# A change to a kernel

A Trainium2 kernel in raw Bass. Each change is traced through the code before it is run; then its result is given, and at the end why.

## The inputs

From the reference program:

~~~python
kernel_name = 'mk_sandwich_d2_jaxref_r8_bc1ee3'
~~~

The reference program's inputs, by name, type and shape:

~~~text
L0_attn_x: float32 [16, 256, 128]
L0_attn_Wq: float32 [128, 128]
L0_attn_Wk1: float32 [128, 128]
L0_attn_Wk2: float32 [128, 128]
L0_attn_Wv: float32 [128, 128]
L0_attn_Wo: float32 [128, 128]
L0_attn_lambda_logit: float32 [16]
L0_ffn_wqkv: float32 [2, 128, 1536]
L0_ffn_q_scale: float32 [2, 64]
L0_ffn_k_scale: float32 [2, 64]
L0_ffn_wo: float32 [2, 512, 128]
L0_ffn_ln_g: float32 [2, 128]
L0_ffn_ln_b: float32 [2, 128]
L0_ffn_w1: float32 [2, 128, 682]
L0_ffn_b1: float32 [2, 682]
L0_ffn_w2: float32 [2, 341, 128]
L0_ffn_b2: float32 [2, 128]
L1_attn_A: float32 [32, 32]
L1_attn_Bm: float32 [32, 32]
L1_attn_C: float32 [128, 32]
L1_attn_D: float32 [128]
L1_attn_W_in: float32 [32, 128]
L1_attn_b_in: float32 [32]
L1_ffn_router_w: float32 [8, 128]
L1_ffn_w_gate: float32 [8, 128, 256]
L1_ffn_w_up: float32 [8, 128, 256]
L1_ffn_w_down: float32 [8, 256, 128]
~~~

## The kernel

This version passes the check below. Parts that the changes do not touch are left out, as marked.

~~~python
import numpy as np
import concourse.bass as bass
from concourse import mybir
from contextlib import ExitStack
FP32 = mybir.dt.float32
BF16 = mybir.dt.bfloat16
ALU = mybir.AluOpType
ACT = mybir.ActivationFunctionType
AX = mybir.AxisListType
P = 128
D = 128
BATCH = 16
T = 256
# ... lines 14 to 16 left out
class Signal:
    opened = []
    def __init__(self, sem, per, base=0):
        self.sem, self.per, self.base = sem, per, base + 1
        self.opened.append(self)
    def early(self, k):
        return k + 1
    def at(self, pair, half, k):
        return pair * (2 * self.per) + (half * self.per + k + self.base)
class Chain(Signal):
    def __init__(self, sem, per, base=0):
# ... lines 28 to 30 left out
        self.eng, self.pair, self.half, self.k = eng, pair, half, 0
# ... lines 32 to 39 left out
    def last(self):
        self.wait(self.k)
    def end(self):
        assert self.k == self.per, f"{self.k} raises a batch, not {self.per}"
def open_signals(eng):
    for signal in Signal.opened:
# ... lines 46 to 51 stand in the diff
CHAIN_B = 6
CHAIN_F = 2
CHAIN_M, CHAIN_M_PRE = 13, 10
def differential_attention(nc, X, consts, weights, load_later):
    H, HD = 16, 8
    GH = 4
    SCALE = HD ** -0.5
    ident, identb, causal, neglam = (consts[k] for k in ("ident", "identb", "causal", "neglam"))
    place, wq, wk, wv, wo = (weights[k] for k in ("place", "wq_rows", "wk_rows", "Wv", "Wo"))
    minus_half = consts["minus_half"]
# ... lines 62 to 68 stand in the diff
        vp = sb("vp", [P, 2, QT, H, 32])
        xn = sb("xn", [P, QT, D])
        xnT = sb("xnT", [P, T])
        st = sb("st", [P, 2, QT, 6])
        mv = sb("mv", [P, 2, QT, 2])
        rs = sb("rs", [P, 2, QT])
        nm = sb("nm", [P, 2, 2, 2])
        Z = sb("Z", [P, 2, H, 2, 2])
        E = sb("E", [P, 2, 2, 384])
        rz = sb("rz", [P, 2, 2])
        cf = sb("cf", [P, 2, 2])
        d = sb("d", [P, 2, 384])
        den = sb("den", [P, 2, H])
# ... lines 82 to 88 stand in the diff
        y = sb("y", [P, QT, D])
        yn = sb("yn", [P, QT, D])
        psS = ps("psS", [P, 2, 2, 512])
        psT = ps("psT", [P, 2, 512])
        psO = ps("psO", [P, T])
        psM = ps("psM", [P, 512])
        E_OT0, E_OT1, E_ONT, E_Y, P_XNT, P_Q, P_K, P_V = range(8)
        USES, PRE = 8, 4
        misc_full = Signal(sem("misc_full"), USES, PRE)
        misc_free = Signal(sem("misc_free"), USES, PRE)
        scored = Signal(sem("scored"), H)
        maxed = Signal(sem("maxed"), H)
        exped = Signal(sem("exped"), H, 2)
# ... lines 102 to 108 stand in the diff
        var_ready = Signal(sem("var_ready"), 2, 1)
        rs_ready = Signal(sem("rs_ready"), 2, 1)
# ... lines 111 to 116 stand in the diff
        def x_of(pair, half):
            return X[:, bass.ds((pair * 2 + (half + 1)) * QT, QT), :]
        @block.sync
        def _(sp):
            open_signals(sp)
# ... lines 122 to 151 stand in the diff
            def maxima(pair, half, h, t):
                s = h % 2
                if t == 0:
                    dve.wait_ge(scored.sem, scored.at(pair, half, h + 1))
# ... lines 156 to 159 left out
            def inverse(pair, half, h):
                s, p = h % 2, half % 2
                dve.wait_ge(exped.sem, exped.at(pair, half, h + 1))
                return own.mark(dve.reciprocal(rz[:, s, :], Z[:, p, h, :, 1]))
            def coefficient(pair, half, h, k):
                s, p = h % 2, half % 2
                own.wait(k)
                return own.mark(dve.scalar_tensor_tensor(out=cf[:, s, :], in0=Z[:, p, h, :, 0],
                                                         scalar=neglam[:, h:h + 1], in1=rz[:, s, :],
                                                         op0=ALU.mult, op1=ALU.mult))
            def mix(pair, half, h, k):
                s = h % 2
                dve.wait_ge(turned.sem, turned.at(pair, half, h - 1))
                own.wait(k)
                for t, c0, c1 in ((0, 0, P), (1, P, 384)):
                    ins = dve.scalar_tensor_tensor(out=d[:, s, c0:c1], in0=E[:, s, 1, c0:c1],
                                                   scalar=cf[:, s, t:t + 1], in1=E[:, s, 0, c0:c1],
                                                   op0=ALU.mult, op1=ALU.add)
                ins.then_inc(mixed.sem, 1)
# ... lines 179 to 197 left out
            def floored(pair, half, t):
                q = (half - 1) % 2
                dve.wait_ge(misc_full.sem, misc_full.at(pair, half, E_OT0 + t + 1))
                ins = dve.scalar_tensor_tensor(out=floor[:, t, :], in0=Z[:, q, :, t, 0], scalar=1e-6,
                                               in1=heads(t)[:, :, HD], op0=ALU.mult, op1=ALU.max)
                if t == 0:
                    own.mark(ins)
                else:
                    ins.then_inc(den_ready.sem, 1)
            def denominators(pair, half, t):
                if t == 0:
                    own.last()
                else:
                    dve.wait_ge(den_ready.sem, den_ready.at(pair, half, 1))
                own.mark(dve.reciprocal(den[:, t, :], floor[:, t, :]))
            def normalise_o(t):
                own.last()
                dve.tensor_tensor(On[:, t, :].rearrange("p (h e) -> p h e", e=HD), heads(t)[:, :, 0:HD],
                                  den[:, t, :].unsqueeze(2).broadcast_to([P, H, HD]), ALU.mult)\
                   .then_inc(misc_free.sem, 1)
            def normalise_y(pair, half, k):
                dve.wait_ge(rs_ready.sem, rs_ready.at(pair, half, k))
                for t in range(QT):
                    own.mark(dve.tensor_scalar(yn[:, t, :], y[:, t, :], mv[:, 1, t, 0:1], rs[:, 1, t:t + 1],
                                               ALU.subtract, ALU.mult))
            def residual(pair, half):
                own.last()
# ... lines 225 to 231 stand in the diff
            aggregate(0)
            guard(0)
            own.restart(own.k)
            assert own.k == 4
            dve.wait_ge(rs_ready.sem, rs_ready.early(1))
            normalise_x(x_of(0, 0))
            for t in range(QT):
                maxima(0, 0, 0, t)
            with dve.Fori(0, LAST) as pair:
                for half in range(2):
# ... lines 242 to 258 stand in the diff
                            aggregate(0)
                        if s == 6:
                            guard(0)
                        if s == 7:
# ... lines 263 to 278 stand in the diff
            for t in range(QT):
                floored(LAST, 0, t)
                denominators(LAST, 0, t)
                normalise_o(t)
            dve.wait_ge(misc_free.sem, misc_free.at(LAST, 0, E_Y + 1))
# ... lines 284 to 286 left out
            normalise_y(LAST, 0, 1)
            residual(LAST, 0)
        @block.scalar
        def _(act):
            def exps(pair, half, h, first=False):
                s, p = h % 2, half % 2
                act.wait_ge(maxed.sem, maxed.at(pair, half, h + 1))
                act.wait_ge(mixed.sem, mixed.at(pair, half, h - 1))
                if h == 0:
                    act.wait_ge(den_ready.sem, den_ready.at(pair, half, 0))
                for t, c0, c1 in ((0, 0, P), (1, P, 384)):
                    for m in range(2):
                        ins = act.activation(E[:, s, m, c0:c1], psS[:, s, m, c0:c1], ACT.Exp,
                                             bias=nm[:, s, t, m:m + 1], accum_out=Z[:, p, h, t, m:m + 1])
                ins.then_inc(exped.sem, 1)
            def evac_d(pair, half, h):
# ... lines 303 to 312 stand in the diff
            def copy(dst, src, full, scale=1.0):
                act.wait_ge(misc_full.sem, full)
                act.activation(dst, src, ACT.Copy, scale=scale).then_inc(misc_free.sem, 1)
            def prepare(use, p, full):
                if use == P_XNT:
                    copy(xnT[:, :], psM[:, 0:T], full)
                elif use == P_Q:
                    copy(qT[:, :, :], psM[:, :].rearrange("p (a t) -> p a t", a=2), full, SCALE)
                elif use == P_K:
                    copy(kT[:, p, :, :], psM[:, :].rearrange("p (a t) -> p a t", a=2), full)
# ... lines 323 to 330 stand in the diff
            exps(0, 0, 0)
            with act.Fori(0, LAST) as pair:
# ... lines 333 to 346 stand in the diff
                                act.wait_ge(scored.sem, scored.at(pair, half, 0))
                            if use == P_V:
# ... lines 349 to 359 stand in the diff
            copy(y[:, :, :], psM[:, T:512].rearrange("p (t n) -> p t n", t=QT), misc_full.at(LAST, 0, E_Y + 1))
        @block.tensor
        def _(pe):
            def scores(pair, half, h):
                s, p = h % 2, half % 2
                pe.wait_ge(exped.sem, exped.at(pair, half, h - 1))
                pe.wait_ge(qm_ready.sem, qm_ready.at(pair, half, h // 2 + 1))
                a, r, j = h // 8, h % 8 // 2, h % 2
                for t, c0, c1 in ((0, 0, P), (1, P, 384)):
                    for m in range(2):
                        rows = slice(32 * (2 * j + m), 32 * (2 * j + m) + 32)
                        pe.matmul(psS[:, s, m, c0:c1], qm[rows, p, a, r, t * P:(t + 1) * P],
                                  kT[rows, p, a, 0:c1 - c0], start=(t == 0), stop=False)
# ... lines 373 to 376 left out
                ins.then_inc(scored.sem, 1)
            def turn(pair, half, h):
                s = h % 2
                pe.wait_ge(mixed.sem, mixed.at(pair, half, h + 1))
                pe.wait_ge(evaced.sem, evaced.at(pair, half, h - 1))
# ... lines 382 to 402 stand in the diff
                if use in (E_OT0, E_OT1):
                    t = use - E_OT0
                    for g in range(H // GH):
                        ins = pe.transpose(psM[:, g * P:(g + 1) * P], OT[:, g, t * P:(t + 1) * P], ident[:, :])
                elif use == E_ONT:
                    for t in range(QT):
                        ins = pe.transpose(lo[:, t * P:(t + 1) * P], On[:, t, :], ident[:, :])
                elif use == E_Y:
# ... lines 411 to 413 left out
                elif use == P_XNT:
                    for t in range(QT):
                        ins = pe.transpose(lo[:, t * P:(t + 1) * P], xn[:, t, :], ident[:, :])
                elif use == P_Q:
                    for a in range(2):
                        ins = pe.matmul((lo, hi)[a], wq[:, a, :], xnT[:, :], start=True, stop=True)
                elif use == P_K:
                    for a in range(2):
                        ins = pe.matmul((lo, hi)[a], wk[:, a, :], xnT[:, :], start=True, stop=True)
                else:
                    for t in range(QT):
# ... lines 425 to 446 stand in the diff
                                pe.wait_ge(otmoved.sem, otmoved.at(pair, half, 0))
                            if use == P_XNT:
# ... lines 449 to 455 stand in the diff
class Layernorms:
    G = 4
    def __init__(self, nc, ctx, name, src, minus_half):
        sem = lambda n: nc.alloc_semaphore(name + n)
# ... lines 460 to 485 left out
    def shifts(self, dve, g):
        dve.wait_ge(self.rs_ready, g + 1)
        dve.scalar_tensor_tensor(out=self.shift[:, g], in0=self.mv[:, g % 2, :, 0], scalar=-1.0, in1=self.rs[:, g],
                                 op0=ALU.mult, op1=ALU.mult).then_inc(self.shift_ready, 1)
# ... lines 490 to 515 left out
def add_normalised(nc, name, X, F, minus_half):
    with ExitStack() as ctx:
# ... lines 518 to 520 left out
        applied, added = nc.alloc_semaphore(name + "applied"), nc.alloc_semaphore(name + "added")
# ... lines 522 to 551 left out
def window_attention(nc, name, F, consts, w):
    H, HD = 8, 64
    NP = H // 2
    W = H * HD
    NW = T // 64
# ... lines 557 to 561 left out
    with ExitStack() as ctx:
        sb = lambda n, shape, dt=FP32: ctx.enter_context(nc.sbuf_tensor(name + n, shape, dt))
        ps = lambda n, shape: ctx.enter_context(nc.psum_tensor(name + n, shape, FP32))
        sem = lambda n: nc.alloc_semaphore(name + n)
# ... lines 566 to 573 left out
        qm = sb("qm", [P, 2, NP, NW, 2, 64])
# ... lines 575 to 577 left out
        Z = sb("Z", [P, 2, NW])
# ... lines 579 to 581 left out
        dT = sb("dT", [P, 2, NW, 2, 64])
        OT = sb("OT", [P, 2, NP, T])
        psQ = ps("psQ", [P, 2 * W])
        psS = ps("psS", [P, 2, 512])
        psT = ps("psT", [P, 512])
        psO = ps("psO", [P, T])
        psM = ps("psM", [P, 2, 512])
        U_TQ0, U_TK0, U_V0, U_TQ1, U_TK1, U_WO, U_V2, U_HT = range(8)
        USES, PRE = 8, 9
# ... lines 591 to 594 left out
        misc_free = Signal(sem("misc_free"), USES, PRE)
# ... lines 596 to 600 left out
        summed = Signal(sem("summed"), QT, 2 * QT)
        qk_ready = Signal(sem("qk_ready"), QT, 2 * QT)
        scored = Signal(sem("scored"), NP)
        maxed = Signal(sem("maxed"), NP)
        exped = Signal(sem("exped"), NP, 2)
        mixed = Signal(sem("mixed"), NP, 2)
        turned = Signal(sem("turned"), NP, 2)
        evaced = Signal(sem("evaced"), NP, 2)
        pved = Signal(sem("pved"), NP, 2)
# ... lines 610 to 612 left out
        zeroed = sem("zeroed")
# ... lines 614 to 616 left out
        LAST = BATCH // 2
# ... lines 618 to 620 left out
        def _(sp):
# ... lines 622 to 626 left out
            sp.wait_ge(misc_free.sem, misc_free.early(3))
            move_v(0)
            with sp.Fori(0, LAST) as pair:
                for half in range(2):
                    sp.wait_ge(misc_free.sem, misc_free.at(pair, half, U_V2 + 1))
                    move_v(1 - half)
            sp.wait_ge(v_moved[0], 32 * (LAST + 1))
            sp.wait_ge(v_moved[1], 32 * LAST)
        @block.gpsimd
        def _(pool):
            def stage(pair, half):
                pool.tensor_copy(staged[:, :, :], f_of(pair, half)).then_inc(stage_full.sem, 1)
            def root_norms(pair, half, t):
                pool.wait_ge(ss_ready.sem, ss_ready.at(pair, half, t + 1))
                pool.tensor_tensor(rn[:, t, :], ss[:, t, :], minus_half[:, 0:2 * H], ALU.pow).then_inc(rn_ready.sem, 1)
# ... lines 642 to 659 left out
        def _(dve):
# ... lines 661 to 670 left out
            def rotate(pair, half, t):
                dve.wait_ge(summed.sem, summed.at(pair, half, t))
# ... lines 673 to 677 left out
            def scale(pair, half, t, used=None):
                dve.wait_ge(parts.sem, parts.at(pair, half, t + 1))
                dve.tensor_tensor(rot[:, :], part[:, 0, :], part[:, 1, :], ALU.add).then_inc(summed.sem, 1)
                dve.wait_ge(summed.sem, summed.at(pair, half, t + 1))
# ... lines 682 to 688 left out
            def maxima(pair, half, g):
                s = g % 2
                dve.wait_ge(scored.sem, scored.at(pair, half, g + 1))
                dve.tensor_reduce(nm[:, s, :], psS[:, s, :].rearrange("p (w k) -> p w k", k=P), axis=AX.X,
                                  op=ALU.max, negate=True).then_inc(maxed.sem, 1)
            def inverse(pair, half, g):
                s = g % 2
                dve.wait_ge(exped.sem, exped.at(pair, half, g + 1))
                return own.mark(dve.reciprocal(rz[:, s, :], Z[:, s, :]))
            def normalise(pair, half, g, k):
                s = g % 2
                dve.wait_ge(turned.sem, turned.at(pair, half, g - 1))
                own.wait(k)
                dve.tensor_tensor(d[:, s], E[:, s], rz[:, s, :].unsqueeze(2).broadcast_to([P, NW, P]), ALU.mult)\
                   .then_inc(mixed.sem, 1)
            def residual(pair, half, full, m):
                dve.wait_ge(misc_full.sem, full)
                fs = f_of(pair, half - 1)
                dve.tensor_tensor(fs, psM[:, m, 0:T].rearrange("p (t n) -> p t n", t=QT), fs, ALU.add)\
                   .then_inc(misc_free.sem, 1)
            dve.memset(hT[:, :, 0:1], 0.0).then_inc(zeroed, 1)
            dve.memset(psO[:, :], 0.0).then_inc(zeroed, 1)
            dve.memset(qm[:], 0.0).then_inc(zeroed, 1)
# ... lines 712 to 748 left out
        def _(act):
            def exps(pair, half, g):
                s = g % 2
                act.wait_ge(maxed.sem, maxed.at(pair, half, g + 1))
                act.wait_ge(mixed.sem, mixed.at(pair, half, g - 1))
# ... lines 754 to 756 left out
                ins.then_inc(exped.sem, 1)
            def evac_d(pair, half, g):
                s = g % 2
                act.wait_ge(turned.sem, turned.at(pair, half, g + 1))
                act.wait_ge(pved.sem, pved.at(pair, half, g - 1))
                act.activation(dT[:, s].rearrange("p w j q -> p (w j q)"), psT[:, :], ACT.Copy)\
                   .then_inc(evaced.sem, 1)
            def move_ot(pair, half, g, p):
                act.wait_ge(pved.sem, pved.at(pair, half, g + 1))
                if g == 0:
                    act.wait_ge(misc_full.sem, misc_full.at(pair, half - 1, U_WO + 1))
                act.activation(OT[:, p, g, :], psO[:, :], ACT.Copy).then_inc(otmoved.sem, 1)
# ... lines 769 to 772 left out
            def use_copy(use, p, full, m):
# ... lines 774 to 788 left out
                ins.then_inc(misc_free.sem, 1)
            act.wait_ge(zeroed, 1)
            for signal, n in ((exped, 2), (mixed, 2), (turned, 2), (evaced, 2), (pved, 1)):
                act.sem_inc(signal.sem, n)
            for n, (use, batch) in enumerate(PEELED):
                if use == U_TQ0:
                    act.wait_ge(zeroed, 3)
# ... lines 796 to 803 left out
            with act.Fori(0, LAST) as pair:
                for half in range(2):
                    copy = lambda use: use_copy(use, 1 - half, misc_full.at(pair, half, use + 1), bank(use))
                    for s in range(NP):
# ... lines 808 to 818 left out
                        if s == 0:
                            act.wait_ge(pved.sem, pved.at(pair, half, 0))
# ... lines 821 to 823 left out
        def _(pe):
            def scores(pair, half, g):
                s, p = g % 2, half % 2
                pe.wait_ge(exped.sem, exped.at(pair, half, g - 1))
# ... lines 828 to 831 left out
                ins.then_inc(scored.sem, 1)
            def turn(pair, half, g):
                s = g % 2
                pe.wait_ge(mixed.sem, mixed.at(pair, half, g + 1))
                pe.wait_ge(evaced.sem, evaced.at(pair, half, g))
                for n in range(NW):
                    ins = pe.transpose(psT[:, n * P:(n + 1) * P], d[:, s, n, :], ident[:, :])
                ins.then_inc(turned.sem, 1)
            def outputs(pair, half, g):
                s, p = g % 2, half % 2
                pe.wait_ge(evaced.sem, evaced.at(pair, half, g + 1))
                pe.wait_ge(otmoved.sem, otmoved.at(pair, half, g))
                out = lambda j: psO[64 * j:64 * j + 64, :]
                vh = lambda j, t: v[:, p, t, (2 * g + j) * HD:(2 * g + j + 1) * HD]
                for j in range(2):
                    pe.matmul(out(j)[:, 0:P], vh(j, 0), dT[:, s, 0:2, j, :], start=True, stop=True)
                for j in range(2):
                    pe.matmul(out(j)[:, P:192], vh(j, 1), dT[:, s, 2, j, :], start=True, stop=True)
                for j in range(2):
                    ins = pe.matmul(out(j)[:, 192:T], vh(j, 2), dT[:, s, 3, j, :], start=True, stop=True)
                ins.then_inc(pved.sem, 1)
# ... lines 853 to 859 left out
            def use_misc(use, free, p, m):
                out = psM[:, m, :]
                pe.wait_ge(misc_free.sem, free)
# ... lines 863 to 879 left out
            for n, (use, batch) in enumerate(PEELED):
                if n == 1:
                    pe.wait_ge(misc_free.sem, misc_free.early(1))
# ... lines 883 to 893 left out
                if use == U_TK0:
                    pe.wait_ge(misc_free.sem, misc_free.early(4))
                    project(0, -1, 0)
            pe.wait_ge(misc_free.sem, misc_free.early(PRE))
            pe.wait_ge(zeroed, 3)
# ... lines 899 to 903 left out
            with pe.Fori(0, LAST) as pair:
                for half in range(2):
                    use = lambda u: use_misc(u, misc_free.at(pair, half, u - 1 + (u in (U_V2, U_HT))), 1 - half,
                                             bank(u))
                    for s in range(NP):
                        if s == 2:
                            pe.wait_ge(misc_free.sem, misc_free.at(pair, half, U_TK1 + 1))
# ... lines 911 to 928 left out
                        if s == 3:
                            pe.wait_ge(misc_free.sem, misc_free.at(pair, half, U_HT + 1))
                            project(pair, half + 1, 0)
            outputs(LAST, -1, NP - 1)
            pe.wait_ge(otmoved.sem, otmoved.at(LAST, 0, 0))
            use_misc(U_WO, misc_free.at(LAST, 0, 0), 1, bank(0))
def feed_forward(nc, name, F, consts, w):
# ... lines 936 to 943 left out
    with ExitStack() as ctx:
        sb = lambda n, shape, dt=FP32: ctx.enter_context(nc.sbuf_tensor(name + n, shape, dt))
        ps = lambda n, shape: ctx.enter_context(nc.psum_tensor(name + n, shape, FP32))
        sem = lambda n: nc.alloc_semaphore(name + n)
# ... lines 948 to 973 left out
        zeroed = sem("zeroed")
# ... lines 975 to 981 left out
        def _(sp):
# ... lines 983 to 989 left out
            sp.wait_ge(zeroed, 1)
# ... lines 991 to 999 left out
        def _(pool):
            pool.memset(z[0:1, :, 0::2, 64:D], 0.0).then_inc(zeroed, 1)
            def rstd(pair, half, k):
                pool.wait_ge(var_ready.sem, var_ready.at(pair, half, k))
                pool.tensor_tensor(rs[:, :], mv[:, :, 1], minus_half[:, 0:NT], ALU.pow).then_inc(rs_ready.sem, 1)
# ... lines 1005 to 1012 left out
        def _(dve):
# ... lines 1014 to 1038 left out
            with dve.Fori(0, PAIRS) as pair:
                for half in range(2):
                    own.begin(dve, pair, half)
                    variance(pair, half + 1)
                    for j, m in parts:
# ... lines 1044 to 1046 left out
                        dve.scalar_tensor_tensor(out=u[0:m, j, :], in0=psA[0:m, j, :], scalar=b1[0:m, j:j + 1],
                                                 in1=gg[0:m, j, :], op0=ALU.add, op1=ALU.mult).then_inc(gated.sem, 1)
# ... lines 1049 to 1100 left out
def state_space(nc, F, consts, w):
# ... lines 1102 to 1107 left out
    with ExitStack() as ctx:
        sb = lambda n, shape, dt=FP32: ctx.enter_context(nc.sbuf_tensor("s_" + n, shape, dt))
        ps = lambda n, shape: ctx.enter_context(nc.psum_tensor("s_" + n, shape, FP32))
        sem = lambda n: nc.alloc_semaphore("s_" + n)
        xT = sb("xT", [P, 2, T])
        U = sb("U", [P, N])
        Hs = sb("H", [P, SEQ, T])
# ... lines 1115 to 1128 left out
        def _(act):
            for b in range(BATCH):
# ... lines 1131 to 1133 left out
                act.activation(xT[:, b % 2, :], psX[:, b % 2, 0:T], ACT.Copy).then_inc(xT_ready, 1)
# ... lines 1135 to 1165 left out
        def _(pe):
# ... lines 1167 to 1184 left out
            for l in range(LEVELS):
# ... lines 1186 to 1188 left out
                a, aT = pw[:, l % 2, 0, :], pw[:, l % 2, 1, :]
                for c in range(2):
# ... lines 1191 to 1193 left out
                    if c == 0 and l < LEVELS - 1:
                        pe.matmul(psP[:, 0:P], aT, a, start=True, stop=True)
                        pe.matmul(psP[:, P:T], a, aT, start=True, stop=True).then_inc(p_full, 1)
# ... lines 1197 to 1206 left out
def mixture_of_experts(nc, X, F, out, consts, w):
# ... lines 1208 to 1214 left out
    with ExitStack() as ctx:
        sb = lambda n, shape, dt=FP32: ctx.enter_context(nc.sbuf_tensor("mx_" + n, shape, dt))
        ps = lambda n, shape: ctx.enter_context(nc.psum_tensor("mx_" + n, shape, FP32))
        sem = lambda n: nc.alloc_semaphore("mx_" + n)
# ... lines 1219 to 1265 left out
        def _(sp):
            open_signals(sp)
            o = out.rearrange("b (t p) d -> p (b t) d", p=P)
            for s in stored:
                sp.sem_inc(s, 1)
# ... lines 1271 to 1292 left out
        def _(act):
            def prepare(pair, half):
                act.wait_ge(x_full.sem, x_full.at(pair, half, 0))
                act.activation(hT[:, half % 2, :], psX[:, :], ACT.Copy).then_inc(h_ready.sem, 1)
# ... lines 1297 to 1479 left out
def build(nc, ins, consts_in, out, stop=None):
    with ExitStack() as ctx:
        sb = lambda name, shape, dt=FP32: ctx.enter_context(nc.sbuf_tensor(name, shape, dt))
        sem = lambda name: nc.alloc_semaphore(name)
# ... lines 1484 to 1486 left out
        first, later = [], []
# ... lines 1488 to 1497 left out
        for k, n, src, at in (("identb", P, "ident", 0), ("causal", P, "causal", 1), ("behind", 4 * P, "behind", 2)):
# ... lines 1499 to 1502 left out
        wA["place"] = sb("place", [P, 4])
# ... lines 1504 to 1542 left out
        with nc.Block() as block:
            @block.sync
            def _(sp):
                for dst, src in first:
                    sp.dma_start(dst, src).then_inc(loaded, 16)
                sp.wait_ge(loaded, 16 * len(first))
# ... lines 1549 to 1558 left out
            def _(act):
                act.wait_ge(loaded, 16 * len(first))
                act.activation(neglam[:, :], neglam[:, :], ACT.Exp, scale=-1.0).then_inc(ready, 1)
            @block.vector
            def _(dve):
                dve.wait_ge(ready, 2)
                dve.tensor_scalar(neglam[:, :], neglam[:, :], -1.0, -1.0, ALU.mult, ALU.add).then_inc(ready, 1)
# ... lines 1566 to 1573 left out
                dve.tensor_reduce(wA["place"][:, :], consts["headrow"][:, :].rearrange("p (g r) -> p r g", r=4),
                                  axis=AX.X, op=ALU.add)
                dve.wait_ge(ready, 3)
                dve.reciprocal(neglam[:, :], neglam[:, :]).then_inc(ready, 1)
        def load_later(sp):
# ... lines 1579 to 1584 stand in the diff
                def _(dve):
                    dve.wait_ge(loaded_later, 16 * len(later))
                    for w in wB:
                        for tab, s in (("cos", "scale"), ("sin", "scaler")):
                            for t in range(QT):
                                dve.tensor_tensor(w[tab][:, t], w[tab][:, t], w[s][:, :, :], ALU.mult)
# ... lines 1591 to 1608 left out
        stored = nc.alloc_semaphore("stored")
# ... lines 1610 to 1622 left out
    for n, first in enumerate((0, 0, 64, 128)):
# ... lines 1624 to 1628 left out
    half = np.arange(0, 64, 2).astype(f)
# ... lines 1630 to 1676 left out
    arrays, ins, consts = {}, {}, {}
# ... lines 1678 to 1686 left out
~~~

## The check

Each version is built for the chip and then run in the instruction-level simulator with its race detector on. The run must end, and the outputs must be finite and agree with the reference within bounds. A version can fail by a data race, a semaphore race, a deadlock, NaN or inf, wrong values, a read of memory that it has not written, or a refusal by the build. The simulator fills memory that was never written with NaN and refuses most reads of bytes that still belong to an earlier tile. The race detector takes semaphore waits and drains, with what follows from them, as order. Queue order serves between TensorE's matmuls and transposes, except in the row-tile case below; on another engine it does not order a compute instruction's write after an earlier compute instruction's read, whatever the distance. It also counts as data races, when nothing orders them, two engines on one PSUM bank and 32-partition quadrant, reads included; two matmuls from different row tiles of one tiling mode into one bank and quadrant; and two Pool instructions in which different Q7 cores both read or both write the same 16 partitions, the cores being counted from each operand's start partition. A wait on an engine's compute instruction covers its earlier compute instructions. Most reads of SBUF or PSUM bytes last written under another tensor's name are refused, padding included.

## Change 1, to the kernel above

~~~diff
--- before.py
+++ after.py
@@ -46,6 +46,10 @@
         eng.sem_inc(signal.sem, 1)
     Signal.opened.clear()
 APART = {}
+LENT = []
+def lent(semaphore):
+    LENT.append(semaphore)
+    return semaphore
 def apart(eng, scratch):
     eng.tensor_tensor(scratch, scratch, scratch, ALU.mult)
 CHAIN_A = 45
@@ -62,7 +66,7 @@
     with ExitStack() as ctx:
         sb = lambda name, shape, dt=FP32: ctx.enter_context(nc.sbuf_tensor("a_" + name, shape, dt))
         ps = lambda name, shape: ctx.enter_context(nc.psum_tensor("a_" + name, shape, FP32))
-        sem = lambda name: nc.alloc_semaphore("a_" + name)
+        sem = lambda name: lent(nc.alloc_semaphore("a_" + name))
         qm = sb("qm", [P, 2, 2, 4, T])
         qT = sb("qT", [P, 2, T])
         kT = sb("kT", [P, 2, 2, T])
@@ -82,7 +86,7 @@
         floor = sb("floor", [P, 2, H])
         dT = sb("dT", [P, 2, 384])
         aT = sb("aT", [P, 2, 384])
-        ones = sb("ones", [P, 32])
+        twos = sb("twos", [P, 32])
         OT = sb("OT", [P, H // GH, T])
         On = sb("On", [P, QT, D])
         OnT = sb("OnT", [P, T])
@@ -102,7 +106,9 @@
         mixed = Signal(sem("mixed"), H, 2)
         turned = Signal(sem("turned"), H, 2)
         evaced = Signal(sem("evaced"), H, 2)
+        positived = Signal(sem("positived"), H, 2)
         pved = Signal(sem("pved"), H // 2, 1)
+        summed = Signal(sem("summed"), H // 2, 1)
         otmoved = Signal(sem("otmoved"), H // GH, 1)
         qm_ready = Signal(sem("qm_ready"), H // 2)
         xn_ready = Signal(sem("xn_ready"), 1, 1)
@@ -111,6 +117,7 @@
         den_ready = Signal(sem("den_ready"), 1)
         added = Signal(sem("added"), 1)
         zeroed = sem("zeroed")
+        begun = sem("begun")
         own = Chain(sem("own"), CHAIN_A, 4)
         block = ctx.enter_context(nc.Block())
         LAST = BATCH // 2
@@ -122,30 +129,43 @@
             load_later(sp)
         @block.gpsimd
         def _(pool):
-            for tile in (vp, OT, Z, dT, aT, d):
+            for tile in (OT, Z, dT, aT, d):
                 pool.memset(tile[:], 1.0 if tile is Z else 0.0).then_inc(zeroed, 1)
             for c0, c1 in ((0, HD), (HD, HD + 1), (HD + 1, 32)):
-                pool.memset(ones[:, c0:c1], 1.0 if c0 == HD else 0.0).then_inc(zeroed, 1)
+                pool.memset(vp[:, :, :, :, c0:c1], -1.0 if c0 == HD else 0.0).then_inc(zeroed, 1)
+                pool.memset(twos[:, c0:c1], 2.0 if c0 == HD else 0.0).then_inc(zeroed, 1)
             def rstd(which, pair, half, k):
                 pool.wait_ge(var_ready.sem, var_ready.at(pair, half, k))
                 pool.tensor_tensor(rs[:, which, :], mv[:, which, :, 1], minus_half[:, 0:QT], ALU.pow)\
                     .then_inc(rs_ready.sem, 1)
-            def mask_heads(half):
-                apart(pool, APART["pool"])
-                for a in range(2):
-                    for r in range(4):
-                        pool.tensor_scalar(qm[:, half % 2, a, r, :], qT[:, a, :], place[:, r:r + 1], 1.0,
-                                           ALU.mult, ALU.mult).then_inc(qm_ready.sem, 1)
+            def mask_heads(half, first, last):
+                for n in range(first, last):
+                    a, r = n // 4, n % 4
+                    pool.tensor_scalar(qm[:, half % 2, a, r, :], qT[:, a, :], place[:, r:r + 1], 1.0,
+                                       ALU.mult, ALU.mult).then_inc(qm_ready.sem, 1)
+            def positive(pair, half, h):
+                s = h % 2
+                pool.wait_ge(evaced.sem, evaced.at(pair, half, h + 1))
+                pool.wait_ge(summed.sem, summed.at(pair, half, h // 2))
+                pool.sem_inc(begun, 1)
+                pool.tensor_scalar(aT[:, s, :], dT[:, s, :], 0.0, None, ALU.max).then_inc(positived.sem, 1)
             rstd(0, 0, 0, 0)
             pool.wait_ge(misc_free.sem, misc_free.early(2))
-            mask_heads(0)
+            apart(pool, APART["pool"])
+            mask_heads(0, 0, 8)
             with pool.Fori(0, LAST) as pair:
                 for half in range(2):
-                    rstd(0, pair, half, 1)
-                    rstd(1, pair, half, 2)
-                    pool.wait_ge(misc_free.sem, misc_free.at(pair, half, P_Q + 1))
-                    pool.wait_ge(scored.sem, scored.at(pair, half, 0))
-                    mask_heads(half + 1)
+                    for h in range(H):
+                        if h == 6:
+                            rstd(0, pair, half, 1)
+                        if h == 12:
+                            rstd(1, pair, half, 2)
+                            pool.wait_ge(misc_free.sem, misc_free.at(pair, half, P_Q + 1))
+                            pool.wait_ge(scored.sem, scored.at(pair, half, 0))
+                            apart(pool, APART["pool"])
+                        if h >= 12:
+                            mask_heads(half + 1, 2 * (h - 12), 2 * (h - 11))
+                        positive(pair, half, h)
             rstd(1, LAST, 0, 1)
         @block.vector
         def _(dve):
@@ -225,7 +245,7 @@
                 xs = x_of(pair, half - 1)
                 dve.tensor_tensor(xs, xs, yn[:, :, :], ALU.add).then_inc(added.sem, 1)
             dve.memset(psO[:, :], 0.0).then_inc(zeroed, 1)
-            dve.wait_ge(zeroed, 10)
+            dve.wait_ge(zeroed, 12)
             own.begin(dve, 0, 0)
             own.restart(0)
             statistics(0, x_of(0, 0))
@@ -242,17 +262,15 @@
                     own.begin(dve, pair, half)
                     for s in range(H):
                         nxt = (pair, half + (s + 1) // H, (s + 1) % H)
-                        if s in (2, 4):
-                            floored(pair, half, s // 2 - 1)
                         maxima(*nxt, 0)
-                        if s in (2, 4):
-                            denominators(pair, half, s // 2 - 1)
                         maxima(*nxt, 1)
                         k = inverse(pair, half, s)
-                        if s in (2, 4):
-                            normalise_o(s // 2 - 1)
                         k = coefficient(pair, half, s, k)
                         mix(pair, half, s, k)
+                        if s in (3, 5):
+                            floored(pair, half, s // 2 - 1)
+                            denominators(pair, half, s // 2 - 1)
+                            normalise_o(s // 2 - 1)
                         if s == 4:
                             statistics(0, x_of(pair, half + 1))
                         if s == 5:
@@ -263,16 +281,16 @@
                             dve.wait_ge(rs_ready.sem, rs_ready.at(pair, half, 1))
                             dve.wait_ge(misc_full.sem, misc_full.at(pair, half - 1, P_XNT + 1))
                             normalise_x(x_of(pair, half + 1))
-                        if s == 9:
+                        if s == 10:
                             dve.wait_ge(misc_free.sem, misc_free.at(pair, half, E_Y + 1))
                             statistics(1, y)
-                        if s == 10:
+                        if s == 11:
                             aggregate(1)
-                        if s == 11:
+                        if s == 12:
                             guard(1)
-                        if s == 12:
+                        if s == 13:
                             normalise_y(pair, half, 2)
-                        if s == 13:
+                        if s == 14:
                             residual(pair, half)
                     own.end()
             own.begin(dve, LAST, 0)
@@ -303,10 +321,10 @@
                 s = h % 2
                 act.wait_ge(turned.sem, turned.at(pair, half, h + 1))
                 act.wait_ge(pved.sem, pved.at(pair, half, h // 2))
-                act.activation(dT[:, s, :], psT[:, s, 0:384], ACT.Copy)
-                act.activation(aT[:, s, :], psT[:, s, 0:384], ACT.Abs).then_inc(evaced.sem, 1)
+                act.wait_ge(positived.sem, positived.at(pair, half, h - 1))
+                act.activation(dT[:, s, :], psT[:, s, 0:384], ACT.Copy).then_inc(evaced.sem, 1)
             def move_ot(pair, half, g):
-                act.wait_ge(pved.sem, pved.at(pair, half, GH // 2 * (g + 1)))
+                act.wait_ge(summed.sem, summed.at(pair, half, GH // 2 * (g + 1)))
                 if g == 0:
                     act.wait_ge(misc_full.sem, misc_full.at(pair, half, E_OT1 + 1))
                 act.activation(OT[:, g, :], psO[:, :], ACT.Copy).then_inc(otmoved.sem, 1)
@@ -323,8 +341,8 @@
                 elif use == P_V:
                     copy(vp[:, p, :, :, 0:HD],
                          psM[:, 0:T].rearrange("p (t h e) -> p t h e", t=QT, e=HD), full)
-            act.wait_ge(zeroed, 10)
-            for signal, n in ((exped, 2), (mixed, 2), (turned, 2), (evaced, 2)):
+            act.wait_ge(zeroed, 12)
+            for signal, n in ((exped, 2), (mixed, 2), (turned, 2), (evaced, 2), (positived, 2)):
                 act.sem_inc(signal.sem, n)
             for n, use in enumerate((P_XNT, P_Q, P_K, P_V)):
                 prepare(use, 0, misc_full.early(n + 1))
@@ -333,14 +351,14 @@
                 for half in range(2):
                     p = (half + 1) % 2
                     for s in range(H):
-                        if s == 6:
+                        if s == 7:
                             copy(OnT[:, :], psM[:, 0:T], misc_full.at(pair, half, E_ONT + 1))
-                        if s == 8:
+                        if s == 9:
                             act.wait_ge(added.sem, added.at(pair, half, 0))
                             copy(y[:, :, :], psM[:, T:512].rearrange("p (t n) -> p t n", t=QT),
                                  misc_full.at(pair, half, E_Y + 1))
-                        if 9 <= s <= 12:
-                            use = P_XNT + s - 9
+                        if 10 <= s <= 13:
+                            use = P_XNT + s - 10
                             if use == P_Q:
                                 act.wait_ge(qm_ready.sem, qm_ready.at(pair, half + 1, 0))
                             if use == P_K:
@@ -349,11 +367,11 @@
                                 act.wait_ge(pved.sem, pved.at(pair, half, 0))
                             prepare(use, p, misc_full.at(pair, half, use + 1))
                         exps(pair, half + (s + 1) // H, (s + 1) % H)
-                        if s == 0:
+                        if s == 1:
                             move_ot(pair, half - 1, H // GH - 1)
+                        if s in (5, 9, 13):
+                            move_ot(pair, half, s // 4 - 1)
                         evac_d(pair, half, s)
-                        if s in (4, 8, 12):
-                            move_ot(pair, half, s // 4 - 1)
             move_ot(LAST, -1, H // GH - 1)
             copy(OnT[:, :], psM[:, 0:T], misc_full.at(LAST, 0, E_ONT + 1))
             act.wait_ge(added.sem, added.at(LAST, 0, 0))
@@ -382,21 +400,26 @@
                 for c in range(3):
                     ins = pe.transpose(psT[:, s, c * P:(c + 1) * P], d[:, s, c * P:(c + 1) * P], ident[:, :])
                 ins.then_inc(turned.sem, 1)
-            def outputs(pair, half, h):
+            def place_of(h):
+                return psO[32 * (h % GH):32 * (h % GH) + 32, :]
+            def numerators(pair, half, h):
                 p, g = half % 2, h // GH
                 pe.wait_ge(evaced.sem, evaced.at(pair, half, h + 2))
                 if h % GH == 0:
                     pe.wait_ge(otmoved.sem, otmoved.at(pair, half, g))
-                out = lambda i: psO[32 * ((h + i) % GH):32 * ((h + i) % GH) + 32, :]
                 for i in range(2):
-                    pe.matmul(out(i), vp[:, p, 0, h + i, :], dT[:, i, 0:T], start=True, stop=False)
+                    pe.matmul(place_of(h + i), vp[:, p, 0, h + i, :], dT[:, i, 0:T], start=True, stop=False)
                 for i in range(2):
-                    pe.matmul(out(i)[:, P:T], vp[:, p, 1, h + i, :], dT[:, i, T:384], start=False, stop=False)
+                    ins = pe.matmul(place_of(h + i)[:, P:T], vp[:, p, 1, h + i, :], dT[:, i, T:384],
+                                    start=False, stop=False)
+                ins.then_inc(pved.sem, 1)
+            def sums(pair, half, h):
+                pe.wait_ge(positived.sem, positived.at(pair, half, h + 2))
                 for i in range(2):
-                    pe.matmul(out(i), ones[:, :], aT[:, i, 0:T], start=False, stop=False)
+                    pe.matmul(place_of(h + i), twos[:, :], aT[:, i, 0:T], start=False, stop=False)
                 for i in range(2):
-                    ins = pe.matmul(out(i)[:, P:T], ones[:, :], aT[:, i, T:384], start=False, stop=True)
-                ins.then_inc(pved.sem, 1)
+                    ins = pe.matmul(place_of(h + i)[:, P:T], twos[:, :], aT[:, i, T:384], start=False, stop=True)
+                ins.then_inc(summed.sem, 1)
             def use_misc(use, p, free):
                 pe.wait_ge(misc_free.sem, free)
                 lo, hi = psM[:, 0:T], psM[:, T:512]
@@ -425,22 +448,24 @@
                         ins = pe.matmul(lo[:, t * P:(t + 1) * P], xnT[:, t * P:(t + 1) * P], wv[:, :],
                                         start=True, stop=True)
                 ins.then_inc(misc_full.sem, 1)
-            pe.wait_ge(zeroed, 10)
+            pe.wait_ge(zeroed, 12)
             pe.wait_ge(xn_ready.sem, xn_ready.early(1))
             for n, use in enumerate((P_XNT, P_Q, P_K, P_V)):
                 use_misc(use, 0, misc_free.early(n))
             pe.wait_ge(misc_free.sem, misc_free.early(PRE))
             scores(0, 0, 0)
             scores(0, 0, 1)
-            SCHEDULE = {1: E_OT0, 3: E_OT1, 5: E_ONT, 7: E_Y, 8: P_XNT, 9: P_Q, 10: P_K, 11: P_V}
+            SCHEDULE = {2: E_OT0, 4: E_OT1, 6: E_ONT, 8: E_Y, 9: P_XNT, 10: P_Q, 11: P_K, 12: P_V}
             with pe.Fori(0, LAST) as pair:
                 for half in range(2):
                     for s in range(H):
                         if s == H - 2:
                             pe.wait_ge(misc_free.sem, misc_free.at(pair, half, USES))
+                        if s % 2 == 1:
+                            sums(pair, half - 1 if s == 1 else half, (s - 3) % H)
                         scores(pair, half + (s + 2) // H, (s + 2) % H)
                         if s % 2 == 0:
-                            outputs(pair, half - 1 if s == 0 else half, (s - 2) % H)
+                            numerators(pair, half - 1 if s == 0 else half, (s - 2) % H)
                         if s in SCHEDULE:
                             use = SCHEDULE[s]
                             if use == E_OT0:
@@ -449,7 +474,8 @@
                                 pe.wait_ge(xn_ready.sem, xn_ready.at(pair, half, 1))
                             use_misc(use, half, misc_free.at(pair, half, use))
                         turn(pair, half, s)
-            outputs(LAST, -1, H - 2)
+            numerators(LAST, -1, H - 2)
+            sums(LAST, -1, H - 2)
             pe.wait_ge(otmoved.sem, otmoved.at(LAST, 0, 0))
             for use in (E_OT0, E_OT1, E_ONT, E_Y):
                 use_misc(use, 0, misc_free.at(LAST, 0, use))
@@ -1579,6 +1605,7 @@
             for dst, src in later:
                 sp.dma_start(dst, src).then_inc(loaded_later, 16)
         differential_attention(nc, X, consts, wA, load_later)
+        nc.clear_and_free_semaphores(LENT)
         if stop != "A":
             with nc.Block() as block:
                 @block.vector
~~~

### Trace

1. The diff, hunk by hunk.
- `LENT`, `lent`: collects the `a_` semaphores; `clear_and_free_semaphores(LENT)` runs after the block.
- `ones` becomes `twos`; new signals `positived` (H, 2), `summed` (H // 2, 1), semaphore `begun`.
- Pool: `vp` is set in three column ranges with -1.0 in column `HD`; `mask_heads` is split over h = 12..15; new `positive` writes `aT = max(dT, 0)`.
- `zeroed` waits go from 10 to 12 on DVE, ACT, PE.
- DVE: `floored`, `denominators`, `normalise_o` move to the end of s = 3, 5; the y steps move one later.
- ACT: `evac_d` loses the Abs and waits on `positived`; `move_ot` waits on `summed` and moves to s = 1, 5, 9, 13; the misc copies move one later.
- PE: `outputs` splits into `numerators` (even s, `pved`) and `sums` (odd s, `summed`); `SCHEDULE` moves one later; same split in the tail.

2. `zeroed`. Pool gives 5 + 3 × 2 = 11, DVE gives 1, total 12. The old count was 6 + 3 + 1 = 10. Consistent. The three `vp` ranges are disjoint.

3. Arithmetic. Row `HD` of each head receives -Σd from `vp` and 2Σmax(d, 0) from `twos`, which is Σ|d|, as before. The P_V copy writes only `0:HD`, so the -1.0 survives. `sums` uses `start=False` on the 32 partitions that `numerators` started one step earlier. `positive` touches SBUF only, all operands from partition 0, which is legal for Pool.

4. Signal values. With `base + 1`, `at(0, 0, k)` is k + 3 for `evaced` and `positived` (start 1 + 2 = 3), and k + 2 for `pved` and `summed`. These start at 1, and the dummy trip for half -1 gives 2: `numerators` at s = 0, `sums` at s = 1.
- `sums(0, -1, 14)` waits `positived` ≥ -16 + 16 + 3 = 3, met by the preload.
- `positive(0, 0, 0)` waits `evaced` ≥ 4 and `summed` ≥ 2. `evac_d(0)` needs `turn(0)` and `pved` ≥ 2, both from PE s = 0. The dummy `sums` follows at s = 1 and reads `aT` as zeroed by the memset.
- `positive(2)` waits `summed` ≥ 3, which is `sums(0)` at PE s = 3; that waits `positived` ≥ 5, meaning `positive(1)`. No cycle.

5. `dT` and `aT`. Can ACT overwrite `dT[:, s]` under Pool's read? `evac_d(h)` waits `positived.at(h - 1)` = h + 2, reached when `positive(h - 2)` completes, the last Pool reader of that slot. PE's read is covered by the `pved` wait. Can Pool overwrite `aT[:, s]` under PE? `summed.at(h // 2)` is the `sums` of heads h - 2, h - 1 (h even), the previous readers. Both lines close it.

6. `psO`. `move_ot(0, 0, 0)` at ACT s = 5 waits `summed` ≥ 4, the `sums(2)` of PE s = 5. `numerators(4)` at PE s = 6 waits `otmoved.at(1)`, raised by that copy. `sums(4)` follows in PE order. At ACT s = 1, `move_ot(0, -1, 3)` waits `summed` ≥ -8 + 8 + 2 = 2, and `numerators(0)` at s = 2 waits for it. The bank is never shared unordered.

7. Cycles through the move. ACT s = 5 also waits `misc_full` for E_OT1, issued at PE s = 4 after `misc_free` from `normalise_o(0)` at the end of DVE s = 3. DVE s = 3 needs `scores(4)` (PE s = 2), `exps(3)` (ACT s = 2) and E_OT0 (PE s = 2, after `move_ot` at ACT s = 1). All are earlier. E_ONT at PE s = 6 needs DVE s = 5, which needs `scores(6)`, `exps(5)` and E_OT1, all from s ≤ 4. Later uses keep the pattern PE s, ACT s + 1: P_V at PE 12, copied at ACT 13, `misc_free.at(USES)` at PE 14.

8. Pool's blocking points. `rstd(0)` at h = 6 waits `guard(0)` at DVE s = 6, which needs `scores(7)` at PE s = 5, after `sums(2)`, which needs only `positive(3)`. `rstd(1)` at h = 12 waits `guard(1)` at DVE s = 12, needing `scores(13)` at PE s = 11, after `sums(8)`. Both close. `scores` for the next half's head 0 at PE s = 14 needs the first mask, issued at h = 12 after the P_Q copy at ACT s = 11. Next-half head 6 needs mask 3, issued at h = 13. Each mask arrives in time. `qT` is rewritten only after `qm_ready.at(pair, half + 1, 0)`, which counts all eight masks, and `scored.at(pair, half, 0)` still guards the `qm` slot.

9. Last trip. Pool's `positive(7, 1, 15)` brings `positived` to 259, and `sums(LAST, -1, 14)` waits 256 - 16 + 16 + 3 = 259. `move_ot(LAST, -1, 3)` waits `summed` ≥ 128 - 8 + 8 + 2 = 130, which is 2 + 128. `evaced` already reaches 259 under the same formula.

10. `Z` with `floored` delayed. It reads `Z[:, q]` of the previous half at s = 3, 5. The next write of that slot is `exps` for h = 0 of the next half, behind the `den_ready` wait, unchanged. `rz` and `cf` per slot: `inverse(s)` rewrites `rz[:, s]` read by `coefficient(s - 2)`, whose mark `mix(s - 2)` waited on. The order of `own.mark` calls changes, but `own.last()` follows each new mark and the count stays 45. In `floored(1)`, `heads(t)` reads `psM` behind `misc_full`; `normalise_o` follows through `den_ready` and `own.last()`. The `Chain` lines 28 to 39 are partly left out.

11. Pool neighbours. The check counts Q7 cores from each operand's start partition. The bodies behind `APART["pool"]` and the start partitions of its scratch are left out. Is any `apart` lost? It stood between `rstd` and the first mask; it still does, in the prologue and at h = 12. New neighbours are mask with `positive`, and `positive` with `rstd(0)`. Their printed operands all start at partition 0, so the same core serves the same 16 partitions in each. No buffer is shared among them. The Trainium skill, GPSIMD Engine Reference, warns of reads of partitions written by a different core; none is printed here.

12. `begun`. It is raised by the sequencer 256 times and never waited on. No wait can be met ambiguously. All new waits have one raising engine after the preload; `positived` is preloaded by ACT's `sem_inc` exactly when `evaced` is, and Pool's first increment follows `evaced` ≥ 4, an ACT instruction after it.

13. The clear. It stands after the `ExitStack` closes the block. Is it ordered after every wait and increment? Later blocks already reuse the SBUF of this one, which needs ordering at the block end, but the lines of `clear_and_free_semaphores` and the block exit are not given, and the Trainium skill does not say. The printed lines show no fault. `Signal.opened` is emptied by `open_signals`, so no freed semaphore is raised again by it.

14. Weighing. No traced wait is unmet and no buffer is left unordered. The open points are the ordering of the clear, a possible semaphore race, and the Pool neighbour rule. The riskiest new access is Pool's read of `dT` and write of `aT`, closed by `act.wait_ge(positived.sem, positived.at(pair, half, h - 1))` and `pool.wait_ge(summed.sem, summed.at(pair, half, h // 2))`. The forecast is a pass.

Verdict before the run: it passes the check (chance of passing: 66 in 100).

### Result

The version passed the check. It also gave the right result on a Trainium2 chip.

## Why change 1 passed

A near version failed with a data race:

~~~text
RaceCondition: Single-core race (core 0)
READ(apart_pool) without proper synchronization with prior op WRITE(apart_pool) which is Pool instruction #34, but this READ is only synchronized with Pool instructions through #27.
Prior Instruction I-218 :  PL TensorTensor wait:S[a_pved]>=R[Pool_tmp_215] out=[dt.float32@apart_pool_set:[[1, 128], [1, 1]]] in=[dt.float32@apart_pool_set:[[1, 128], [1, 1]], dt.float32@apart_pool_set:[[1, 128], [1, 1]]] op=AluOpType.mult 
[cut]
~~~

From that version to this one (the hunks that bear on the fault; 13 others are left out):

~~~diff
--- before.py
+++ after.py
@@ -141,6 +147,6 @@
                 s = h % 2
                 pool.wait_ge(evaced.sem, evaced.at(pair, half, h + 1))
-                pool.wait_ge(pved.sem, pved.at(pair, half, h // 2))
-                apart(pool, APART["pool"])
+                pool.wait_ge(summed.sem, summed.at(pair, half, h // 2))
+                pool.sem_inc(begun, 1)
                 pool.tensor_scalar(aT[:, s, :], dT[:, s, :], 0.0, None, ALU.max).then_inc(positived.sem, 1)
             rstd(0, 0, 0, 0)
@@ -153,11 +159,11 @@
                         if h == 6:
                             rstd(0, pair, half, 1)
-                        if h == 11:
+                        if h == 12:
                             rstd(1, pair, half, 2)
                             pool.wait_ge(misc_free.sem, misc_free.at(pair, half, P_Q + 1))
                             pool.wait_ge(scored.sem, scored.at(pair, half, 0))
                             apart(pool, APART["pool"])
-                        if 11 <= h <= 14:
-                            mask_heads(half + 1, 2 * (h - 11), 2 * (h - 10))
+                        if h >= 12:
+                            mask_heads(half + 1, 2 * (h - 12), 2 * (h - 11))
                         positive(pair, half, h)
             rstd(1, LAST, 0, 1)
@@ -318,7 +322,8 @@
                 act.wait_ge(turned.sem, turned.at(pair, half, h + 1))
                 act.wait_ge(pved.sem, pved.at(pair, half, h // 2))
+                act.wait_ge(positived.sem, positived.at(pair, half, h - 1))
                 act.activation(dT[:, s, :], psT[:, s, 0:384], ACT.Copy).then_inc(evaced.sem, 1)
             def move_ot(pair, half, g):
-                act.wait_ge(pved.sem, pved.at(pair, half, GH // 2 * (g + 1)))
+                act.wait_ge(summed.sem, summed.at(pair, half, GH // 2 * (g + 1)))
                 if g == 0:
                     act.wait_ge(misc_full.sem, misc_full.at(pair, half, E_OT1 + 1))
~~~

The easiest break is the scratch of `apart`: `eng.tensor_tensor(scratch, scratch, scratch, ALU.mult)` reads what the previous call wrote. The deciding rule comes from the message: a Pool read must be synchronized with the earlier Pool write, and queue order did not count.

The near version called `apart(pool, APART["pool"])` in every `positive`, right after the wait on `pved`. That matches `I-218`, a TensorTensor on `apart_pool` with `wait:S[a_pved]`. The read is a later `apart`, the only printed reader of that scratch; the message is cut before naming which call.

This version puts `pool.sem_inc(begun, 1)` there, which touches no memory. The added wait `positived.at(pair, half, h - 1)` reaches only `positive(h - 2)`, so it would not have ordered neighbouring calls (not run).

`apart` remains in the prologue and at `h == 12`, once per half, and a chain orders each call after the one before:
- Eight masks follow each `apart` and raise `qm_ready`.
- ACT waits `qm_ready.at(pair, half + 1, 0)`, 1 + 8 = 9 on the first trip, before the `P_Q` copy.
- That copy raises `misc_free`.
- Pool waits `misc_free.at(pair, half, P_Q + 1)` before the next `apart`.

A wait on an engine's compute instruction covers its earlier compute instructions. The passing kernel before the change had the same chain.

The trace in hindsight. Steps 4 to 9 decided the pass: their values recount correctly (259 for `positived`, 130 for `summed`), and step 5 closes `dT` and `aT`. About `apart`, step 11 asked only whether a call was lost. Its list of new Pool neighbours is also incomplete: it omits `positive` after `positive` and `rstd(1)` after `positive`. It never tested one `apart` against the previous one on the shared scratch, the access on which the near version failed; the `qm_ready` to `misc_free` chain closes it. Steps 10, 11 and 13 rested on left-out lines: the `Chain` body, the scratch, and the block exit with the clear. The run settles the doubts on the clear and on Pool neighbours for the checker, and the chip run gave the right result.

To carry over. When a change adds or moves a Pool instruction that reads and writes a scratch in place, trace a semaphore chain from each call to the next one; the checker does not take Pool queue order as ordering that read after that write.
